# A change to a kernel

A Trainium2 kernel in raw Bass. Each change is traced through the code before it is run; then its result is given, and at the end why.

## The inputs

From the reference program:

~~~python
kernel_name = 'mk_macaron_d1_jaxref_r4_bab598'
_drawn_inputs = setup_inputs
def setup_inputs(seed: int=0):
    np.random.seed(seed)
    _w = jnp.asarray
    def _L0_attn_setup():
        import jax, jax.numpy as jnp
        import numpy as np
        import math
        HIDDEN = 512
        NUM_HEADS = 16
        HEAD_SIZE = HIDDEN // NUM_HEADS
        BATCH = 2
        SEQ = 512
        key = jax.random.key(seed)
        k_x, k_wq, k_bq, k_wo, k_bo = jax.random.split(key, 5)
        scale_in = 1.0 / math.sqrt(HIDDEN)
        return {'x': jax.random.normal(k_x, (BATCH, SEQ, HIDDEN), dtype=jnp.float32), 'Wqkv': jax.random.normal(k_wq, (HIDDEN, 3 * HIDDEN), dtype=jnp.float32) * scale_in, 'bqkv': jax.random.normal(k_bq, (3 * HIDDEN,), dtype=jnp.float32) * 0.01, 'Wo': jax.random.normal(k_wo, (HIDDEN, HIDDEN), dtype=jnp.float32) * scale_in, 'bo': jax.random.normal(k_bo, (HIDDEN,), dtype=jnp.float32) * 0.01}
    _L0_attn_in = _L0_attn_setup()
    def _L0_ffn_setup():
        import jax, jax.numpy as jnp
        import numpy as np
        B, S, D_IN, D_OUT = (4, 512, 512, 512)
        EPS = 1e-10
        key = jax.random.key(seed)
        kx, kw, kb = jax.random.split(key, 3)
        x = jax.random.normal(kx, (B, S, D_IN), dtype=jnp.float32)
        weight = jax.random.normal(kw, (D_OUT, D_IN), dtype=jnp.float32) * 0.02
        bias = jax.random.normal(kb, (D_OUT,), dtype=jnp.float32) * 0.02
        return {'x': x, 'weight': weight, 'bias': bias}
    _L0_ffn_in = _L0_ffn_setup()
    _d = {'L0_attn_x': _L0_attn_in['x'], 'L0_attn_Wqkv': _L0_attn_in['Wqkv'], 'L0_attn_bqkv': _L0_attn_in['bqkv'], 'L0_attn_Wo': _L0_attn_in['Wo'], 'L0_attn_bo': _L0_attn_in['bo'], 'L0_ffn_weight': _L0_ffn_in['weight'], 'L0_ffn_bias': _L0_ffn_in['bias']}
    _x0 = _d['L0_attn_x']
    _d['L0_attn_x'] = jax.random.normal(jax.random.fold_in(jax.random.key(seed), 1), (4, 1024, 512), dtype=_x0.dtype)
    del _x0
    return _d
def setup_inputs(seed=0):
    import zlib
    import numpy as np
    out = dict(_drawn_inputs(seed))
    spreads = {}
    factors = {'L0_attn_bqkv': 5.845, 'L0_attn_bo': 5.996}
    for name, (base, spread) in spreads.items():
        noise = np.random.default_rng([zlib.crc32(name.encode()), seed]).standard_normal(out[name].shape)
        drawn = base * np.exp(spread * noise) if base else spread * noise
        out[name] = jnp.asarray(drawn.astype(out[name].dtype))
    for name, factor in factors.items():
        out[name] = (out[name] * factor).astype(out[name].dtype)
    return out
~~~

## The kernel

This version passes the check below. Parts that the changes do not touch are left out, as marked.

~~~python
import itertools
from contextlib import ExitStack
import concourse.bass as bass
from concourse import mybir
F32 = mybir.dt.float32
F32R = mybir.dt.float32r
BF16 = mybir.dt.bfloat16
ALU = mybir.AluOpType
ACT = mybir.ActivationFunctionType
AX = mybir.AxisListType.X
P = 128
B, S, D = 4, 1024, 512
HEADS, HD = 16, 32
TILES = S // P
KC = D // P
GROUPS = HEADS // 4
CW = 512
CHUNKS = S // CW
QPC = CW // P
# ... lines 20 to 24 left out
HI, LO = 0, 1
K_, Q_ = 0, 1
# ... lines 27 to 30 left out
CHUNK_STEPS = [len(k) for k in KEYS]
STEPS = sum(CHUNK_STEPS)
NSTEP = STEPS * GROUPS
# ... lines 34 to 36 left out
VG = GROUPS - 1
HALF = CW // 2
# ... lines 39 to 42 left out
def diagonal(i):
    c, keys = step_of(i)
    return keys[0] >= QPC * c
def live(i):
    c, keys = step_of(i)
    return first_query(c, keys[0]) if len(keys) == 1 else P
# ... lines 49 to 103 stand in the diff
    "V.4 | A | X1.0",
# ... lines 105 to 175 stand in the diff
    " | | | ",
    "T1.0 | | | W W",
    "T1.1 F1.0 | | | W",
    "T1.2 F1.1 | | | W",
    "T1.3 F1.2",
# ... lines 181 to 198 left out
    [("QK", g, j) for g in (1, 2, 3) for j in (K_, Q_)] + [("WO", g) for g in range(KC)]
WAT = {w: n for n, w in enumerate(WEIGHTS)}
DIRECT = 6
RAW = 4
KEPT = 3
# ... lines 204 to 220 stand in the diff
        out = []
        for word in text.split():
            if word in nxt:
                u = next(nxt[word], None)
                if u is not None:
# ... lines 226 to 228 left out
            of = ended if kind in ("O", "T3", "F2", "X3") else values if kind == "V" else b + 1
            if kind in ("LV", "LO"):
                of = b
# ... lines 232 to 236 left out
    def rows(text, b, ended, values):
        parts = (text.split("|") + ["", "", ""])[:4]
        return [words(part, b, ended, values) for part in parts]
    slots = [Slot(-1, None, q, rows(text, -1, -1, 0)) for q, text in enumerate(HEAD_ROWS)]
    for b in range(B):
# ... lines 242 to 250 stand in the diff
    return slots
SLOTS = plan()
USES = [u for s in SLOTS for u in s.uses()]
assert len(USES) == len(set(USES))
SPLIT = {u: n for n, u in enumerate([u for s in SLOTS for kinds in ("T1 T2 T3", "P") for u in s.uses()
# ... lines 256 to 258 left out
TRANSPOSED = [u for u in USES if u[0] in ("T1", "T2", "T3")]
TURN = {u: n for n, u in enumerate(TRANSPOSED)}
# ... lines 261 to 264 left out
NORMALISED = [[u for u in s.uses() if u in TURN] for s in SLOTS[1:]] + [[]]
# ... lines 266 to 271 left out
SUM, TURNED, BIAS = ("setup", 0), [("setup", 1 + n) for n in range(KC)], ("setup", 1 + KC)
BY_ACT = (0, 2)
RING = 7
NPROB = 3
def homes():
    free, at, total = [0] * NPROB, [], None
# ... lines 278 to 296 left out
class Banks:
    def __init__(self):
        self.of, self.held, self.full, self.freed = {}, {}, {}, {}
        holder, at, full, freed = [None] * RING, 0, 0, 0
# ... lines 301 to 306 left out
                holder[at % RING] = (u, i)
                at += 1
        def use(u):
            nonlocal full, freed
            take(u, 4 if u[0] == "A" else 1)
# ... lines 312 to 318 stand in the diff
            use(("setup", k))
        for s in SLOTS:
            if s.step is not None:
                take(("S", s.b, s.step), 4)
            for u in s.uses():
                use(u)
BANKS = Banks()
def macaron_kernel(nc, x, wqkv, bqkv, wo, bo, wf, bf, out):
    with ExitStack() as ctx:
        def sb(name, shape, dt=F32):
            return ctx.enter_context(nc.sbuf_tensor(name, shape, dt))
        def sem(name):
            return ctx.enter_context(nc.semaphore(name))
# ... lines 332 to 337 left out
        hn = sb("hn", [P, 2, D])
        v = sb("v", [P, TILES, D])
        vx = sb("vx", [P, TILES, P])
        kT = [sb(f"kT{n}", [P, 2, S], F32R) for n in range(2)]
        qT = sb("qT", [P, 3, 2, CW], F32R)
        mneg = sb("mneg", [P, CHUNKS, CW], F32R)
# ... lines 344 to 350 stand in the diff
        onesr = sb("onesr", [P, P], F32R)
        hb = sb("hb", [P, D])
        bo2 = sb("bo2", [P, D])
        bqk = sb("bqk", [P, 3 * KC])
        small = sb("small", [P, 8])
        asum = sb("asum", [P, KC])
        st6 = sb("st6", [P, 3, 2, 6])
        mv = sb("mv", [P, 3, TILES, 2])
        ve = sb("ve", [P, 3, TILES])
        rstd = sb("rstd", [P, 3, TILES])
# ... lines 361 to 364 left out
        xscr = nc.dram_tensor("residual_scratch", [B, S, D], F32, kind="Internal").ap()
        bank = [ctx.enter_context(nc.psum_tensor(f"bank{n}", [P, CW], F32)) for n in range(8)]
        accv = bank[7]
        ring_full, ring_free, v_done = sem("ring_full"), sem("ring_free"), sem("v_done")
        hi_done = sem("hi_done")
# ... lines 370 to 375 stand in the diff
        o_hi, o_split = sem("o_hi"), sem("o_split")
        w_hi, w_split = sem("w_hi"), sem("w_split")
        w_raw = [sem(f"w_raw{n}") for n in range(RAW)]
        w_kept = [sem(f"w_kept{n}") for n in range(len(WEIGHTS))]
        wqk_in, wv_in, wo_in = [sem(f"wqk_in{j}") for j in range(2)], sem("wv_in"), sem("wo_in")
        st_done = [sem(f"st_done{n}") for n in range(3)]
# ... lines 382 to 387 stand in the diff
        x_in = [sem(f"x_in{t}") for t in range(NX)]
        x_out = [sem(f"x_out{t}") for t in range(NX)]
        mrow_in = [sem(f"mrow_in{c}") for c in range(CHUNKS)]
        set_wf, set_wo, set_b, set_bqk = [sem(f"set_wf{n}") for n in range(KC)], sem("set_wo"), sem("set_b"), sem("set_bqk")
        set_sum, set_sign, set_wfT, set_bias = sem("set_sum"), sem("set_sign"), sem("set_wfT"), sem("set_bias")
        set_pool, set_dve, set_hb = sem("set_pool"), sem("set_dve"), sem("set_hb")
        set_act = sem("set_act")
        def full(u):
            return BANKS.full[u]
        def freed(u, i=0):
            return BANKS.freed[u] + i + 1
        def psum(u, i=0):
            return bank[BANKS.of[u][i]][:, :]
# ... lines 401 to 404 left out
        def block_tiles(u):
            _, b, g, c, kc, tiles = u
            return [(j, r, HALF * j, CW if kc < c else P * (r + 1), 0 if kc < c else CW - P * r)
                    for j, r in enumerate(tiles)]
        def tile(b, t):
            return b * TILES + t + 1
        def group(b, g):
            return b * GROUPS + g + 1
        def step(b, n):
            return b * NSTEP + n
# ... lines 415 to 422 left out
        def last_step(u):
            _, b, g, c = u
            return step(b, STEPS * g + (STEPS if c else CHUNK_STEPS[0]) - 1)
        def blocks(u):
# ... lines 427 to 429 left out
        def xw(kind, b, t):
            return ("X1" if kind in ("T1", "F1", "T2", "X1") else "X3", b, t)
        def x_tile(w):
            return xt[:, XAT[w] % NX, :]
        def loaded(w):
            return x_in[XAT[w] % NX], 16 * (XAT[w] // NX + 1)
# ... lines 436 to 441 left out
        def ended(u):
            return (group(u[1], u[2]) - 1) * CHUNKS + u[3]
        def before(b, g):
            return (b, g - 1) if g else (b - 1, GROUPS - 1)
        def query_piece(b, g, c):
            return qT[:, (group(b, g) * CHUNKS + c) % 3, :, :]
        def chunk(b, n):
            return o[:, (b * NCH + n) % NO, :]
        def output_runs(u):
            _, b, t = u
# ... lines 452 to 490 left out
        def _(sp):
# ... lines 492 to 497 left out
                sp.dma_start(x_tile(w), (x if kind == "X1" else xscr)[b, P * t:P * t + P, :])\
                    .then_inc(x_in[XAT[w] % NX], 16)
            def load_raw(n):
                w = WEIGHTS[n]
                if n >= RAW:
                    sp.wait_ge(w_split, n - RAW + 1)
                to = raw(n).rearrange("p (k n) -> p k n", k=KC) if w[0] == "QK" else raw(n)
                sp.dma_start(to, source(w)).then_inc(w_raw[n % RAW], 16)
            for n in range(KC):
                sp.dma_start(prob[:, 0, n, :], wf[P * n:P * n + P, :]).then_inc(set_wf[n], 16)
            sp.dma_start(bqk[:, :], bqkv.rearrange("(k p) -> p k", p=P), allow_slow_non_contiguous=True).then_inc(set_bqk, 16)
            load_x(("X1", 0, 0))
            sp.dma_start(v[:, 0:KC, :], wo.rearrange("(k p) n -> p k n", p=P)).then_inc(set_wo, 16)
            load_x(("X1", 0, 1))
            sp.dma_start(hb[:, :], bf.partition_broadcast(P)).then_inc(set_b, 16)
            load_raw(0)
            load_raw(1)
            sp.dma_start(bo2[:, :], bo.partition_broadcast(P)).then_inc(set_b, 16)
# ... lines 516 to 521 left out
            def keep(n):
                sp.wait_ge(w_split, n + 1)
                sp.dma_start(wscr[n], home(WEIGHTS[n]).bitcast(F32)).then_inc(w_kept[n], 16)
            def load_qk(u):
                _, b, g, j, _ = u
# ... lines 527 to 529 left out
                sp.wait_ge(w_kept[n], 16)
                sp.wait_ge(ring_full, full(u))
                sp.dma_start(wqk[:, j, :, :, :].rearrange("p l k n -> p l (k n)").bitcast(F32), wscr[n])\
                    .then_inc(wqk_in[j], 16)
            def rows(u):
# ... lines 535 to 540 stand in the diff
                    load_x(w)
                elif kind == "LO":
                    sp.wait_ge(ring_full, full(("V", b, TILES - 1)))
                    for g in range(KC):
                        sp.wait_ge(w_kept[WAT["WO", g]], 16)
                        sp.dma_start(wvo[:, :, g, :].bitcast(F32), wscr[WAT["WO", g]]).then_inc(wo_in, 16)
                elif kind == "LV":
                    sp.wait_ge(ring_full, full(("O", b - 1, TILES - 1)))
                    for k in range(KC):
                        sp.wait_ge(w_kept[WAT["WV", k]], 16)
                        sp.dma_start(wvo[:, :, k, :].bitcast(F32), wscr[WAT["WV", k]]).then_inc(wv_in, 16)
            def store(u):
                kind, b, t = u
                w = xw(kind, b, t)
                if kind == "T2":
                    sp.wait_ge(xb_done[1], tile(b, t))
                    sp.dma_start(xscr[b, P * t:P * t + P, :], x_tile(w)).then_inc(x_out[XAT[w] % NX], 16)
                else:
                    sp.wait_ge(ring_free, freed(u))
                    sp.dma_start(out[b, P * t:P * t + P, :], x_tile(w)).then_inc(x_out[XAT[w] % NX], 16)
            for k, s in enumerate(SLOTS):
# ... lines 562 to 564 left out
                for u in SLOTS[k - 1].uses() if k else []:
                    if u[0] == "F2":
                        store(u)
                for n in SLOTS[k - 1].weights if k else []:
                    keep(n)
                    if n + RAW < len(WEIGHTS):
# ... lines 571 to 579 stand in the diff
                if u[0] == "F2":
                    store(u)
            for n in range(NX):
                sp.wait_ge(x_out[n], 16 * len(XLOADS[n::NX]))
        @block.gpsimd
        def _(pool):
# ... lines 586 to 590 left out
            nc.gpsimd.affine_select(out=ident[:, :], in_=ident[:, :], compare_op=ALU.not_equal, fill=1.0, base=0,
                                    pattern=[[-1, P]], channel_multiplier=1).then_inc(set_pool, 1)
            nc.gpsimd.affine_select(out=mask[:, CW:CW + P], in_=mask[:, CW:CW + P], compare_op=ALU.is_ge, fill=NEG,
                                    base=0, pattern=[[-1, P]], channel_multiplier=1).then_inc(set_pool, 1)
# ... lines 595 to 611 stand in the diff
                to = x_tile(xw(kind, b, t))
                pool.wait_ge(hn_done, TURN[u] + 1)
                if (l, b, t) == (1, 0, 0):
                    pool.wait_ge(ring_free, freed(BIAS))
                nc.gpsimd.tensor_tensor(to, to, (bo2 if l == 1 else hb)[:, :], ALU.add).then_inc(xb_done[l], 1)
            def add(n):
                f = chunk_first(n)
                if n == f:
                    return
                if diagonal(n % STEPS):
                    pool.wait_ge(masked, diagonals(n))
                else:
                    pool.wait_ge(s_exp, 4 * n + 4)
                pool.wait_ge(value_done, f + 1)
                for j, (to, of) in enumerate(additions(n, slice(3, 4))):
                    if ADDED[n - 1]:
                        pool.wait_ge(added_pool, ADDED[n - 1] + j)
                    nc.gpsimd.tensor_tensor(to, to, of, ALU.add).then_inc(added_pool, 1)
            def split_output(u):
                _, b, t = u
                to = split_tile(u)
# ... lines 633 to 642 left out
            def first_rsqrt(k):
                for u in SLOTS[k].uses() if k < len(SLOTS) else []:
                    if u[0] == "T1":
                        rsqrt(u[1], 0, u[2])
            first_rsqrt(1)
            pool.wait_ge(set_b, 32)
            nc.gpsimd.tensor_scalar(hb[:, :], hb[:, :], 0.5, 0.0, ALU.mult, ALU.add).then_inc(set_hb, 1)
# ... lines 650 to 671 stand in the diff
                for u in NORMALISED[k]:
                    add_bias(u)
                if s.step is None:
                    residual_rsqrt(s)
# ... lines 676 to 678 left out
        def _(dve):
            wn, wt = prob[:, 0, :, :], prob[:, 1, :, :]
            for n in range(KC):
                dve.wait_ge(set_wf[n], 16)
                nc.vector.tensor_reduce(asum[:, n:n + 1], wn[:, n, :], AX, ALU.add, apply_absolute_value=True).then_inc(set_sum, 1)
            def thresholds():
                of = psum(SUM)[:, 0:1]
                dve.wait_ge(ring_full, full(SUM))
                nc.vector.tensor_scalar(small[:, 2:3], of, 0.5 / (D * D), 0.5 * EPS_FFN, ALU.mult, ALU.add).then_inc(set_dve, 1)
                nc.vector.tensor_scalar(small[:, 3:4], of, -0.5 / (D * D), -0.5 * EPS_FFN, ALU.mult, ALU.add).then_inc(set_dve, 1)
                nc.vector.tensor_scalar(small[:, 5:6], of, 0.5 / (D * D), None, ALU.mult).then_inc(ring_free, 1)
                dve.wait_ge(ring_free, freed(SUM))
# ... lines 691 to 697 left out
            def feedforward_weights():
                for n in range(KC):
                    if n not in BY_ACT:
                        dve.wait_ge(ring_full, full(TURNED[n]))
                        nc.vector.tensor_copy(wfT[:, n, :], psum(TURNED[n])).then_inc(ring_free, 1)
            def output_bias():
                dve.wait_ge(set_bias, 1)
                dve.wait_ge(set_b, 32)
                nc.vector.tensor_tensor(bo2[:, :], psum(BIAS), bo2[:, :], ALU.add).then_inc(ring_free, 1)
            def stats(w, l):
                _, b, t = w
                s = st6[:, l, t % 2, :]
# ... lines 710 to 730 stand in the diff
                    i = nc.vector.tensor_tensor(dst, src, hi.bitcast(F32), ALU.subtract)
                else:
                    i = nc.vector.scalar_tensor_tensor(dst, src, first[0], hi.bitcast(F32), first[1], ALU.subtract)
                i.then_inc(ring_free, 1)
            def residual(u, l):
                kind, b, t = u
                dve.wait_ge(ring_full, full(u))
                to = x_tile(xw(kind, b, t))
                if l == 1:
                    dve.wait_ge(*loaded(xw(kind, b, t)))
                    nc.vector.tensor_tensor(to, psum(u), to, ALU.add).then_inc(ring_free, 1)
                else:
                    dve.wait_ge(xb_done[l], tile(b, t))
                    nc.vector.scalar_tensor_tensor(to, psum(u), small[:, 5:6], to, ALU.mult, ALU.add).then_inc(ring_free, 1)
            def maximum(u):
                _, b, g, c, kc, _ = u
                dve.wait_ge(ring_full, full(u))
                for h in range(4):
# ... lines 749 to 751 left out
                    for j, r, at, n, off in block_tiles(u):
                        of, to = psum(u, h)[:, at:at + n], mst[:, c + kc, 4 * h + r:4 * h + r + 1]
# ... lines 754 to 762 left out
            def add(n):
                f = chunk_first(n)
                if n == f:
                    return
                if diagonal(n % STEPS):
                    dve.wait_ge(masked, diagonals(n))
                else:
                    dve.wait_ge(s_exp, 4 * n + 3)
                dve.wait_ge(value_done, f + 1)
                for j, (to, of) in enumerate(additions(n, slice(0, 3))):
# ... lines 773 to 786 stand in the diff
                    maximum(u)
                elif kind == "P":
                    _, b, g, j, c = u
                    to = query_piece(b, g, c) if j == Q_ else kT[g % 2][:, :, CW * c:CW * c + CW]
# ... lines 791 to 796 stand in the diff
                elif kind in ("T1", "T3"):
                    to = split_tile(taker(u))
                    low(u, to[:, LO, :, :], blocks(u), to[:, HI, :, :])
                elif kind in ("F1", "O", "F2"):
                    residual(u, {"F1": 0, "O": 1, "F2": 2}[kind])
            first_stats(-1)
            thresholds()
# ... lines 804 to 828 stand in the diff
                for u in s.uses():
                    if u[0] in ("F1", "O"):
                        dve.wait_ge(ring_free, freed(u))
                        stats(xw(*u), 1 if u[0] == "F1" else 2)
# ... lines 833 to 835 left out
        def _(act):
            act.wait_ge(set_pool, 6)
            nc.scalar.activation(small[:, 6:7], ones[:, 0:1], ACT.Exp).then_inc(set_act, 1)
            nc.scalar.activation(small[:, 7:8], ones[:, 0:1], ACT.Identity).then_inc(set_act, 1)
            act.wait_ge(set_bqk, 16)
            for n in range(KC):
                nc.scalar.activation(o[:, 0, P * n:P * n + P], ones[:, :], ACT.Identity, scale=0.0,
                                     bias=bqk[:, 2 * KC + n:2 * KC + n + 1]).then_inc(set_act, 1)
            for n in BY_ACT:
                act.wait_ge(ring_full, full(TURNED[n]))
                nc.scalar.activation(wfT[:, n, :], psum(TURNED[n]), ACT.Identity).then_inc(set_wfT, 1)
            def high(u):
                kind, b = u[0], u[1]
                act.wait_ge(ring_full, full(u))
                if kind == "P":
                    _, b, g, j, c = u
                    to = query_piece(b, g, c) if j == Q_ else kT[g % 2][:, :, CW * c:CW * c + CW]
                    i = nc.scalar.activation(to[:, HI, :], psum(u), ACT.Identity,
                                             bias=bias_of(j, g))
                elif kind == "T2":
                    i = nc.scalar.activation(hT[:, HI, :, P * u[2]:P * u[2] + P], blocks(u), ACT.Identity)
                else:
                    at = HAT[taker(u)]
                    if at >= 2:
                        act.wait_ge(ring_full, full(HEAVY[at - 2]))
                    i = nc.scalar.activation(split_tile(taker(u))[:, HI, :, :], blocks(u), ACT.Identity)
                i.then_inc(hi_done, 1)
            def keep_values(u):
                _, b, t = u
                act.wait_ge(ring_full, full(u))
                if b and t == 0:
                    act.wait_ge(value_done, step(b - 1, STEPS * VG))
                parts = v_parts(b)
                for at, to in parts:
                    i = nc.scalar.activation(to[:, t, :], psum(u)[:, at], ACT.Identity)
                i.then_inc(v_done, 1)
            def row(u):
# ... lines 873 to 879 stand in the diff
                elif at == NO - RAW - 2 * (KEPT - 1):
                    for w in range(DIRECT, len(WEIGHTS)):
                        act.wait_ge(w_kept[w], 16)
                act.wait_ge(value_done, step(b, g * STEPS + (STEPS if c else CHUNK_STEPS[0])))
                nc.scalar.activation(chunk(b, CHUNKS * g + c), accv[:, :], ACT.Identity).then_inc(accv_free, 1)
            def high_weights(n):
                act.wait_ge(w_raw[n % RAW], 16 * (n // RAW + 1))
# ... lines 887 to 898 stand in the diff
            def exponentials(b, n):
                off = live(n % STEPS)
                at = step(b, n)
                held = [m for m in range(at) if HOME[m] == HOME[at]][-1:]
# ... lines 903 to 909 stand in the diff
                        act.wait_ge(added_pool, ADDED[m])
                for h in range(4):
                    nc.scalar.activation(prob[:, HOME[at], h, off:CW], psum(("S", b, n), h)[:, off:CW], ACT.Exp, scale=SCALE)\
                        .then_inc(s_exp, 1)
            for k, s in enumerate(SLOTS):
                b = s.b
                if s.step is not None:
                    act.wait_ge(s_full, step(b, s.step) + 1)
# ... lines 918 to 921 left out
                    elif i == 0 and step(b, s.step):
                        evacuate(*before(b, g), 1)
                elif (b, s.row) == (B, 0):
                    evacuate(B - 1, GROUPS - 1, 1)
# ... lines 926 to 937 stand in the diff
                    elif u[0] == "V":
                        keep_values(u)
                for n in s.weights:
                    high_weights(n)
        @block.tensor
        def _(pe):
            def bank_free(u, i=0):
# ... lines 945 to 947 left out
                if w in [TURNED[n] for n in BY_ACT]:
                    pe.wait_ge(set_wfT, BY_ACT.index(TURNED.index(w)) + 1)
                elif w[0] == "S":
                    pe.wait_ge(s_exp, 4 * step(w[1], w[2]) + n + 1)
                elif w[0] == "V":
                    pe.wait_ge(v_done, VALUES[w] + 1)
                elif w[0] == "A":
# ... lines 955 to 960 stand in the diff
            for n in range(KC):
                pe.wait_ge(set_sum, n + 1)
                m = nc.tensor.matmul(psum(SUM)[:, 0:1], ones[:, :], asum[:, n:n + 1], start=(n == 0), stop=(n == KC - 1))
            m.then_inc(ring_full, 1)
            for n in range(KC):
# ... lines 966 to 972 left out
                for k in range(KC):
                    m = nc.tensor.transpose(psum(TURNED[k])[:, P * n:P * n + P], prob[:, 1, n, P * k:P * k + P], ident[:, :])
                    if n == KC - 1:
                        m.then_inc(ring_full, 1)
            pe.wait_ge(set_pool, 7)
            def products(u, left, right):
# ... lines 979 to 981 left out
                m.then_inc(ring_full, 1)
            def use(u):
# ... lines 984 to 986 left out
                if kind in ("T1", "T2", "T3"):
                    t = u[2]
                    pe.wait_ge(hn_done, TURN[u] + 1)
# ... lines 990 to 1017 left out
                elif kind == "P":
                    _, b, g, j, c = u
                    if g == 0:
                        pe.wait_ge(ring_free, freed(("T2", b, QPC * c + QPC - 1)))
# ... lines 1022 to 1026 left out
                elif kind == "A":
                    _, b, g, c, kc, _ = u
                    pe.wait_ge(ring_free, freed(("P", b, g, Q_, c)))
                    if kc:
                        pe.wait_ge(ring_free, freed(("P", b, g, K_, kc)))
                    for j, r, at, keys, _ in block_tiles(u):
                        n = max(HALF, keys)
                        for h in range(4):
                            if j == 0:
                                bank_free(u, h)
                            row = slice(HD * h, HD * h + HD)
# ... lines 1038 to 1040 left out
                    m.then_inc(ring_full, 1)
                elif kind == "M":
                    _, b, g, c = u
                    if c == 0:
                        pe.wait_ge(a_max, block_at(maxima(b, g, 0)[-1]))
                    else:
                        pe.wait_ge(mcol_done, group(b, g))
# ... lines 1048 to 1053 stand in the diff
                    for h in range(4):
                        m = nc.tensor.matmul(psum(u)[HD * h:HD * h + HD, :], ones[:, 0:HD], prob[:, HOME[chunk_first(n)], h, :],
                                             start=True, stop=True)
                    m.then_inc(ring_full, 1)
            def scores(b, n):
# ... lines 1059 to 1063 left out
                for term, (x, y) in enumerate(((HI, HI), (LO, HI), (HI, LO))):
                    for kb, off, at in parts:
                        for h in range(4):
                            if term == 0 and kb == keys[0]:
                                bank_free(u, h)
                            row = slice(HD * h, HD * h + HD)
# ... lines 1070 to 1074 left out
                for kb, off, at in parts:
                    for h in range(4):
                        row = slice(HD * h, HD * h + 1)
# ... lines 1078 to 1080 left out
            def values(b, n):
# ... lines 1082 to 1092 left out
                for j, kb in enumerate(keys):
                    off = first_query(c, kb)
                    of = off - HALF * j
# ... lines 1096 to 1131 left out
~~~

## The check

Each version is built for the chip and then run in the instruction-level simulator with its race detector on. The run must end, and the outputs must be finite and agree with the reference within bounds. A version can fail by a data race, a semaphore race, a deadlock, NaN or inf, wrong values, a read of memory that it has not written, or a refusal by the build. The simulator fills memory that was never written with NaN and refuses most reads of bytes that still belong to an earlier tile.

## Change 1, to the kernel above

~~~diff
--- before.py
+++ after.py
@@ -49,55 +49,57 @@
 DIAGONALS = [i for i in range(STEPS) if diagonal(i)]
 def maxima(b, g, c):
     return [("A", b, g, c, kc, tiles) for kc, tiles in QUERIES[c]]
+def direct(b, g):
+    return (b, g) == (B - 1, GROUPS - 1)
 def pieces(b, g):
     second = (Q_, K_) if g == 0 else (K_, Q_)
     return [("P", b, g, K_, 0), ("P", b, g, Q_, 0)] + [("P", b, g, j, 1) for j in second]
 GROUP0_ROWS = (
     "P | A | LO",
-    "C M P | A | X3.0",
+    "E M P | A | X3.0",
     "P | A | X3.1",
-    "O.0 | A | X3.2",
-    "C O.1 | A | X3.3",
-    "T3.0 O.2 | A",
-    "M F2.0 | A | X3.4",
+    "N O.0 | A | X3.2",
+    "E O.1 | A | X3.3",
+    "C T3.0 O.2 | A",
+    "N M F2.0 | A | X3.4",
     "T3.1 O.3 | A",
-    "T3.2 F2.1 | A | X3.5",
+    "C T3.2 F2.1 | A | X3.5",
     "F2.2 P | A",
 )
 GROUP1_ROWS = (
     "T3.3 P | A | X3.6",
-    "C M F2.3 P | A | X3.7",
+    "E M F2.3 P | A | X3.7",
     "P | A",
-    "O.4 | A",
-    "C O.5 | A",
-    "T3.4 O.6 | A",
-    "M F2.4 | A",
+    "N O.4 | A",
+    "E O.5 | A",
+    "C T3.4 O.6 | A",
+    "N M F2.4 | A",
     "T3.5 O.7 | A | X1.0",
-    "T3.6 F2.5 | A | LV X1.1",
+    "C T3.6 F2.5 | A | LV X1.1",
     "T3.7 F2.6 P | A | X1.2",
 )
 GROUP2_ROWS = (
     "T1.0 F2.7 P | A | X1.3",
-    "C M T1.1 F1.0 P | A | X1.4",
+    "E M T1.1 F1.0 P | A | X1.4",
     "T1.2 F1.1 P | A | X1.5",
-    "T1.3 F1.2 | A | X1.6",
-    "C T2.0 T1.4 F1.3 | A",
-    "T2.1 T1.5 F1.4 | A | X1.7",
-    "M T1.6 F1.5 | A",
+    "N T1.3 F1.2 | A | X1.6",
+    "E T2.0 T1.4 F1.3 | A",
+    "C T2.1 T1.5 F1.4 | A | X1.7",
+    "N M T1.6 F1.5 | A",
     "T2.2 T1.7 F1.6 | A",
-    "T2.3 F1.7 | A",
+    "C T2.3 F1.7 | A",
     "T2.4 P | A",
 )
 GROUP3_ROWS = (
     "T2.5 P | A",
-    "C M T2.6 V.0 | A",
+    "E M T2.6 V.0 | A",
     "T2.7 V.1 | A",
-    "P | A",
-    "C P | A",
-    "V.2 | A",
-    "M V.3 V.4 | A",
+    "N P | A",
+    "E P | A",
+    "C V.2 | A",
+    "N M V.3 V.4 | A",
     "V.5 | A",
-    "V.6 V.7 | A",
+    "C V.6 V.7 | A",
     "P | A",
 )
 FIRST_ROWS = (
@@ -105,71 +107,107 @@
     "M V.5 | A | X1.1 | W",
     "P | A | X1.2",
     "V.6 | A | X1.3 | W",
-    "C V.7 | A | X1.4",
+    "E V.7 | A | X1.4",
     "T1.0 | A | X1.5 | W",
-    "M F1.0 | A | X1.6",
+    "N M F1.0 | A | X1.6",
     "T1.1 | A | | W",
-    "F1.1 | A",
+    "C F1.1 | A",
     "T1.2 P | A",
 )
 FIRST_GROUP1_ROWS = (
     "F1.2 P | A",
-    "C M P | A",
+    "E M P | A",
     "T1.3 P | A",
-    "F1.3 | A",
-    "C T1.4 | A",
-    "F1.4 | A",
-    "M | A",
+    "N F1.3 | A",
+    "E T1.4 | A",
+    "C F1.4 | A",
+    "N M | A",
     "T1.5 | A",
-    "F1.5 | A",
+    "C F1.5 | A",
     "P | A",
 )
 FIRST_GROUP2_ROWS = (
     "P | A",
-    "C M T2.0 P | A",
+    "E M T2.0 P | A",
     "T2.1 T1.6 P | A | X1.7",
-    "F1.6 | A",
-    "C T2.2 | A",
-    "T2.3 T1.7 | A",
-    "M F1.7 | A",
+    "N F1.6 | A",
+    "E T2.2 | A",
+    "C T2.3 T1.7 | A",
+    "N M F1.7 | A",
     "T2.4 T2.5 | A",
-    "T2.6 T2.7 | A",
+    "C T2.6 T2.7 | A",
     "P | A",
 )
 FIRST_GROUP3_ROWS = (
     "P | A",
-    "C M V.0 | A",
+    "E M V.0 | A",
     "V.1 | A",
+    "N P | A",
+    "E P | A",
+    "C V.2 | A",
+    "N M V.3 V.4 | A",
+    "V.5 | A",
+    "C V.6 V.7 | A",
     "P | A",
-    "C P | A",
-    "V.2 | A",
-    "M V.3 V.4 | A",
-    "V.5 | A",
-    "V.6 V.7 | A",
+)
+LAST_GROUP0_ROWS = (
+    "P | A | LO",
+    "E M P | A | X3.0",
+    "P | A | X3.1",
+    "N O.0 | A | X3.2",
+    "E O.1 | A",
+    "C T3.0 O.2 | A | X3.3",
+    "N M F2.0 | A",
+    "T3.1 O.3 | A | X3.4",
+    "C F2.1 | A",
     "P | A",
 )
+LAST_GROUP1_ROWS = (
+    "P | A | X3.5",
+    "E M T3.2 P | A",
+    "F2.2 P | A | X3.6",
+    "N O.4 | A",
+    "E T3.3 O.5 | A | X3.7",
+    "C F2.3 | A",
+    "N M T3.4 O.6 | A",
+    "F2.4 | A",
+    "C T3.5 O.7 | A",
+    "P | A",
+)
+LAST_GROUP2_ROWS = (
+    "P | A",
+    "E M P | A",
+    "P | A",
+    "N F2.5 | A",
+    "E T3.6 | A",
+    "C F2.6 | A",
+    "N M | A",
+    " | A",
+    "C T3.7 | A",
+    " | A",
+)
 LAST_ROWS = (
-    " | A",
-    "C M | | X3.0",
+    "F2.7 | A",
+    "E M | | X3.0",
     " | | X3.1",
-    "C | | X3.2",
+    "N E | | X3.2",
     "O.0 | | X3.3",
-    "O.1",
+    "C O.1",
     "T3.0 O.2 | | X3.4",
     "T3.1 F2.0 O.3 | | X3.5",
     "T3.2 F2.1",
-    "T3.3 F2.2",
+    "T3.3",
 )
 TAIL_ROWS = (
-    "F2.3 | | X3.6",
-    "C | | X3.7",
+    "F2.2 | | X3.6",
+    "E F2.3 | | X3.7",
     "O.4",
     "O.5",
     "T3.4 O.6",
     "T3.5 O.7",
-    "T3.6 F2.4",
-    "T3.7 F2.5",
-    "F2.6",
+    "F2.4",
+    "T3.6 F2.5",
+    "T3.7 F2.6",
     "F2.7",
 )
 HEAD_ROWS = (
@@ -204,17 +242,19 @@
 class Slot:
     def __init__(self, b, step, row, rows):
         self.b, self.step, self.row = b, step, row
-        self.whole, self.blocks, self.loads, weights = rows
+        whole, self.blocks, self.loads, weights = rows
+        self.whole = [u for u in whole if u[0] != "N"]
+        self.inverses = [u for u in whole if u[0] == "N"]
         self.weights = [n for _, n in weights]
     def uses(self):
-        sums = [u for u in self.whole if u[0] == "C"]
-        return sums + self.blocks + [u for u in self.whole if u[0] != "C"]
+        sums = [u for u in self.whole if u[0] == "E"]
+        return sums + self.blocks + [u for u in self.whole if u[0] != "E"]
 def plan():
     nxt = {
         "P": iter([u for b in range(B) for g in range(GROUPS) for u in pieces(b, g)]),
         "A": iter([u for b in range(B) for g in range(GROUPS) for c in range(CHUNKS) for u in maxima(b, g, c)]),
-        **{kind: iter([(kind, b, g, c) for b in range(B) for g in range(GROUPS) for c in range(CHUNKS)])
-           for kind in ("M", "C")},
+        **{kind: iter([(kind, b, g, c) for b in range(B) for g in range(GROUPS) for c in range(CHUNKS)
+                       if kind in ("M", "E") or not direct(b, g)]) for kind in ("M", "E", "N", "C")},
         "W": iter([("W", n) for n in range(len(WEIGHTS))]),
     }
     def words(text, b, ended, values):
@@ -242,9 +282,11 @@
         if b == 0:
             texts = FIRST_ROWS + FIRST_GROUP1_ROWS + FIRST_GROUP2_ROWS + FIRST_GROUP3_ROWS
         else:
-            texts = GROUP0_ROWS + GROUP1_ROWS + GROUP2_ROWS + (LAST_ROWS if b == B - 1 else GROUP3_ROWS)
+            texts = GROUP0_ROWS + GROUP1_ROWS + GROUP2_ROWS + GROUP3_ROWS
+        if b == B - 1:
+            texts = LAST_GROUP0_ROWS + LAST_GROUP1_ROWS + LAST_GROUP2_ROWS + LAST_ROWS
         for n, text in enumerate(texts):
-            ended = b if b == B - 1 and n >= STEPS * VG else b - 1
+            ended = b if b == B - 1 and n > STEPS * VG else b - 1
             values = b if b == 0 and n < STEPS else b + 1
             slots.append(Slot(b, n, None, rows(text, b, ended, values)))
     slots += [Slot(B, None, q, rows(text, B, B - 1, B)) for q, text in enumerate(TAIL_ROWS)]
@@ -312,7 +354,7 @@
             if u != BIAS:
                 full += 1
                 self.full[u] = full
-            if u[0] not in ("A", "V", "M") and u not in [TURNED[n] for n in BY_ACT]:
+            if u[0] not in ("A", "V", "M", "E") and u not in [TURNED[n] for n in BY_ACT]:
                 self.freed[u] = freed
                 freed += len(self.of[u])
         for k in range(SETUP_USES):
@@ -344,7 +386,14 @@
         prob = sb("prob", [P, NPROB, 4, CW])
         o = sb("o", [P, NO, CW])
         masked_scores = sb("masked_scores", [P, 2, CW])
-        inverse = sb("inverse", [P, CW])
+        sums = sb("sums", [P, CW])
+        rall = sb("rall", [8, CW], F32R)
+        pick = sb("pick", [8, P], F32R)
+        scol = sb("scol", [P, 4 * QPC])
+        rcol = sb("rcol", [P, 4 * QPC])
+        rsplit = sb("rsplit", [P, 2, 4 * QPC], F32R)
+        nmean = sb("nmean", [P, 3, TILES])
+        shift = sb("shift", [P, 3, TILES])
         mask = sb("mask", [P, CW + P], BF16)
         ident = sb("ident", [P, P])
         ones = sb("ones", [P, P])
@@ -370,6 +419,8 @@
         s_full, s_exp = sem("s_full"), sem("s_exp")
         masked = sem("masked")
         a_max, row_done, inverse_done = sem("a_max"), sem("row_done"), sem("inverse_done")
+        sums_out, sums_in, rall_in, pick_set, piece_done = (sem("sums_out"), sem("sums_in"), sem("rall_in"), sem("pick_set"),
+                                                            sem("piece_done"))
         added, added_pool = sem("added"), sem("added_pool")
         accv_free = sem("accv_free")
         value_done = sem("value_done")
@@ -382,6 +433,7 @@
         mv_done = [sem(f"mv_done{n}") for n in range(3)]
         ve_done = [sem(f"ve_done{n}") for n in range(3)]
         rs_done = [sem(f"rs_done{n}") for n in range(3)]
+        shift_done = [sem(f"shift_done{n}") for n in range(3)]
         hn_done = sem("hn_done")
         xb_done = [sem(f"xb_done{n}") for n in range(3)]
         mcol_done = sem("mcol_done")
@@ -535,6 +587,19 @@
                 _, b, g, c = u
                 sp.wait_ge(row_done, ROWS[u] + 1)
                 sp.dma_start(mneg[0:P:HD, c, :].bitcast(F32), mrow[:, c, :].bitcast(F32)).then_inc(mrow_in[c], 16)
+            def sums_to_columns(u):
+                sp.wait_ge(sums_out, ended(u) + 1)
+                if ended(u):
+                    sp.wait_ge(inverse_done, 3 * ended(u) - 2)
+                sp.dma_start(scol[:, :], sums[0:P:HD, :].rearrange("h (j x) -> h j x", x=4 * QPC)).then_inc(sums_in, 16)
+            def inverse_rows(u):
+                _, b, g, c = u
+                sp.wait_ge(inverse_done, 3 * ended(u) + 3)
+                if ended(u):
+                    sp.wait_ge(ring_full, full(("C", b, g, c - 1) if c else ("C", *before(b, g), 1)))
+                for part in (HI, LO):
+                    sp.dma_start(rall[4 * part:4 * part + 4, :].bitcast(F32).rearrange("h (j x) -> h j x", x=4 * QPC),
+                                 rsplit[:, part, :].bitcast(F32)).then_inc(rall_in, 16)
             def load(w):
                 kind, b = w[0], w[1]
                 if kind in ("X1", "X3"):
@@ -571,9 +636,13 @@
                         load_raw(n + RAW)
                 for w in s.loads:
                     load(w)
+                for u in s.inverses:
+                    inverse_rows(u)
                 for u in s.uses():
                     if u[0] == "M":
                         rows(u)
+                    elif u[0] == "E" and not direct(u[1], u[2]):
+                        sums_to_columns(u)
                     elif u[0] == "P" and u[4] == CHUNKS - 1:
                         load_qk(u)
             for u in SLOTS[-1].uses():
@@ -595,17 +664,26 @@
             pool.wait_ge(set_pool, 6)
             nc.gpsimd.memset(onesr[:, :].bitcast(F32), 1.0).then_inc(set_pool, 1)
             pool.wait_ge(set_pool, 7)
+            nc.gpsimd.memset(pick[:, :].bitcast(F32), 0.0).then_inc(pick_set, 1)
+            for part in (HI, LO):
+                pool.wait_ge(pick_set, part + 1)
+                to = pick[:, :].rearrange("p (h n) -> p h n", h=4)
+                nc.gpsimd.affine_select(out=to, in_=to.bitcast(F32), compare_op=ALU.not_equal, fill=1.0, base=-4 * part,
+                                        pattern=[[-1, 4], [0, HD]], channel_multiplier=1).then_inc(pick_set, 1)
             def weights(n):
                 to = home(WEIGHTS[n])
                 pool.wait_ge(w_hi, n + 1)
                 nc.gpsimd.tensor_tensor(to[:, LO, :], raw(n), to[:, HI, :].bitcast(F32), ALU.subtract).then_inc(w_split, 1)
             def rsqrt(b, l, t):
-                pool.wait_ge(mv_done[l], tile(b, t))
+                pool.wait_ge(mv_done[l], 2 * tile(b, t))
                 nc.gpsimd.tensor_scalar(ve[:, l, t:t + 1], mv[:, l, t, 1:2], 1.0, EPS_LN, ALU.mult, ALU.add)\
                     .then_inc(ve_done[l], 1)
                 pool.wait_ge(ve_done[l], tile(b, t))
                 nc.gpsimd.tensor_tensor(rstd[:, l, t:t + 1], ve[:, l, t:t + 1], small[:, 4:5], ALU.pow)\
                     .then_inc(rs_done[l], 1)
+                pool.wait_ge(rs_done[l], tile(b, t))
+                nc.gpsimd.tensor_tensor(shift[:, l, t:t + 1], nmean[:, l, t:t + 1], rstd[:, l, t:t + 1], ALU.mult)\
+                    .then_inc(shift_done[l], 1)
             def add_bias(u):
                 kind, b, t = u
                 l = int(kind[1]) - 1
@@ -650,22 +728,22 @@
             pool.wait_ge(set_hb, 1)
             for k, s in enumerate(SLOTS):
                 after = SLOTS[k + 1] if k + 1 < len(SLOTS) else None
+                if s.step is not None and step(s.b, s.step):
+                    add(step(s.b, s.step) - 1)
+                elif (s.b, s.row) == (B, 0):
+                    add(B * NSTEP - 1)
                 if k and SLOTS[k - 1].step is not None:
                     residual_rsqrt(SLOTS[k - 1])
                 first_rsqrt(k + 2 if s.step is None else k + 1)
                 if s.step is not None:
                     i = s.step % STEPS
                     n = step(s.b, s.step)
-                    if n:
-                        add(n - 1)
                     if diagonal(i):
                         at, m = live(i), len(step_of(i)[1])
                         part = prob[:, HOME[n], :, at:at + m * P].rearrange("p h (m q) -> p h m q", m=m)
                         pool.wait_ge(s_exp, 4 * n + 4)
                         nc.gpsimd.affine_select(out=part, in_=part, compare_op=ALU.is_ge, fill=0.0, base=0,
                                                 pattern=[[0, 4], [0, m], [1, P]], channel_multiplier=-1).then_inc(masked, 1)
-                if (s.b, s.row) == (B, 0):
-                    add(B * NSTEP - 1)
                 for u in after.uses() if after is not None else []:
                     if u[0] == "O":
                         split_output(u)
@@ -710,21 +788,14 @@
                 nc.vector.bn_stats(s, x_tile(w)).then_inc(st_done[l], 1)
                 dve.wait_ge(st_done[l], tile(b, t))
                 nc.vector.bn_aggr(mv[:, l, t, :], s).then_inc(mv_done[l], 1)
+                dve.wait_ge(mv_done[l], 2 * tile(b, t) - 1)
+                nc.vector.tensor_scalar(nmean[:, l, t:t + 1], mv[:, l, t, 0:1], -1.0, None, ALU.mult).then_inc(mv_done[l], 1)
             def first_stats(k):
                 for u in SLOTS[k + 2].uses() if k + 2 < len(SLOTS) else []:
                     if u[0] == "T1":
                         w = xw(*u)
                         dve.wait_ge(*loaded(w))
                         stats(w, 0)
-            def normal(u):
-                kind, b, t = u
-                l = int(kind[1]) - 1
-                k = TURN[u]
-                if k >= 2:
-                    dve.wait_ge(ring_full, full(TRANSPOSED[k - 2]))
-                dve.wait_ge(rs_done[l], tile(b, t))
-                nc.vector.tensor_scalar(hn[:, k % 2, :], x_tile(xw(kind, b, t)), mv[:, l, t, 0:1], rstd[:, l, t:t + 1],
-                                        ALU.subtract, ALU.mult).then_inc(hn_done, 1)
             def low(u, dst, src, hi, first=None):
                 dve.wait_ge(hi_done, split(u))
                 if first is None:
@@ -773,14 +844,35 @@
                     if ADDED[n - 1]:
                         dve.wait_ge(added, ADDED[n - 1] + j)
                     nc.vector.tensor_tensor(to, to, of, ALU.add).then_inc(added, 1)
+            def inverse(u):
+                at = 3 * ended(u)
+                dve.wait_ge(sums_in, 16 * ended(u) + 16)
+                nc.vector.reciprocal(rcol[:, :], scol[:, :]).then_inc(inverse_done, 1)
+                if ended(u):
+                    dve.wait_ge(rall_in, 32 * ended(u))
+                dve.wait_ge(inverse_done, at + 1)
+                nc.vector.tensor_copy(rsplit[:, HI, :], rcol[:, :]).then_inc(inverse_done, 1)
+                dve.wait_ge(inverse_done, at + 2)
+                nc.vector.tensor_tensor(rsplit[:, LO, :], rcol[:, :], rsplit[:, HI, :].bitcast(F32), ALU.subtract)\
+                    .then_inc(inverse_done, 1)
             def scaled(u):
                 _, b, g, c = u
                 dve.wait_ge(ring_full, full(u))
-                nc.vector.reciprocal(inverse[:, :], psum(u)).then_inc(inverse_done, 1)
-                dve.wait_ge(inverse_done, ended(u) + 1)
                 dve.wait_ge(accv_free, ended(u) + 1)
                 of = chunk(b, CHUNKS * g + c)
-                nc.vector.tensor_tensor(of, of, inverse[:, :], ALU.mult).then_inc(ring_free, 1)
+                nc.vector.tensor_tensor(of, of, psum(u), ALU.mult).then_inc(ring_free, 1)
+            def over_sums(u):
+                _, b, g, c = u
+                dve.wait_ge(ring_full, full(u))
+                dve.wait_ge(accv_free, ended(u) + 1)
+                for r in range(QPC):
+                    at = slice(P * r, P * r + P)
+                    of = chunk(b, CHUNKS * g + c)[:, at]
+                    if c:
+                        dve.wait_ge(piece_done, r + 1)
+                    nc.vector.reciprocal(sums[:, at], psum(u)[:, at]).then_inc(inverse_done, 1)
+                    dve.wait_ge(inverse_done, 3 * ended(("E", b, g, 0)) + QPC * c + r + 1)
+                    nc.vector.tensor_tensor(of, of, sums[:, at], ALU.mult).then_inc(piece_done, 1)
             def use(u):
                 kind, b = u[0], u[1]
                 if kind == "A":
@@ -791,6 +883,8 @@
                     low(u, to[:, LO, :], psum(u), to[:, HI, :], (bias_of(j, g), ALU.add))
                 elif kind == "C":
                     scaled(u)
+                elif kind == "E" and direct(u[1], u[2]):
+                    over_sums(u)
                 elif kind == "T2":
                     at = slice(P * u[2], P * u[2] + P)
                     low(u, hT[:, LO, :, at], blocks(u), hT[:, HI, :, at])
@@ -804,25 +898,17 @@
             signs()
             for k, s in enumerate(SLOTS):
                 if k == 0:
-                    for u in NORMALISED[0]:
-                        normal(u)
                     feedforward_weights()
                     output_bias()
                 if s.step is None:
                     first_stats(k)
-                if s.step is not None and step(s.b, s.step):
-                    add(step(s.b, s.step) - 1)
-                elif (s.b, s.row) == (B, 0):
-                    add(B * NSTEP - 1)
-                if s.step is None and k > 1:
-                    for u in NORMALISED[k]:
-                        normal(u)
+                for u in s.inverses:
+                    inverse(u)
                 for u in s.uses():
                     if u not in PRODUCTS:
                         use(u)
-                if s.step is not None or k == 1:
-                    for u in NORMALISED[k]:
-                        normal(u)
+                if s.step is not None:
+                    add(step(s.b, s.step))
                 for u in s.uses():
                     if u in PRODUCTS:
                         use(u)
@@ -873,7 +959,7 @@
                 act.wait_ge(ring_full, full(u))
                 nc.scalar.activation(mrow[:, u[3], :], psum(u)[0:4 * QPC, 0:P], ACT.Identity, scale=-1.0).then_inc(row_done, 1)
             def evacuate(b, g, c):
-                at = ended(("C", b, g, c))
+                at = ended(("E", b, g, c))
                 if at >= NO:
                     pb, pn = (at - NO) // NCH, (at - NO) % NCH
                     act.wait_ge(o_split, pb * TILES + QPC * (pn % CHUNKS + 1))
@@ -887,12 +973,32 @@
                 if n >= DIRECT + KEPT:
                     act.wait_ge(w_kept[n - KEPT], 16)
                 nc.scalar.activation(home(WEIGHTS[n])[:, HI, :], raw(n), ACT.Identity).then_inc(w_hi, 1)
+            def sums_away(u):
+                act.wait_ge(ring_full, full(u))
+                if ended(u):
+                    act.wait_ge(sums_in, 16 * ended(u))
+                nc.scalar.activation(sums[:, :], psum(u), ACT.Identity).then_inc(sums_out, 1)
+            def normal(u):
+                kind, b, t = u
+                l = int(kind[1]) - 1
+                k = TURN[u]
+                if k >= 2:
+                    act.wait_ge(ring_full, full(TRANSPOSED[k - 2]))
+                if l == 0:
+                    act.wait_ge(*loaded(xw(kind, b, t)))
+                act.wait_ge(shift_done[l], tile(b, t))
+                nc.scalar.activation(hn[:, k % 2, :], x_tile(xw(kind, b, t)), ACT.Identity, bias=shift[:, l, t:t + 1],
+                                     scale=rstd[:, l, t:t + 1]).then_inc(hn_done, 1)
             def high_output(u):
                 _, b, t = u
                 at = HAT[u]
                 if at >= 2:
                     act.wait_ge(ring_full, full(HEAVY[at - 2]))
-                act.wait_ge(ring_free, freed(("C", b, GROUPS - 1, t // QPC)))
+                if direct(b, GROUPS - 1):
+                    act.wait_ge(ring_free, freed(("C", b, GROUPS - 2, t // QPC)))
+                    act.wait_ge(piece_done, t + 1)
+                else:
+                    act.wait_ge(ring_free, freed(("C", b, GROUPS - 1, t // QPC)))
                 for g, n, of in output_runs(u):
                     i = nc.scalar.activation(split_tile(u)[:, HI, g:g + n, :], of, ACT.Identity)
                 i.then_inc(o_hi, 1)
@@ -903,7 +1009,7 @@
                 for m in held:
                     if chunk_first(m) == m:
                         i = m % STEPS
-                        act.wait_ge(ring_full, full(("C", m // NSTEP, m % NSTEP // STEPS, 1 if i else 0)))
+                        act.wait_ge(ring_full, full(("E", m // NSTEP, m % NSTEP // STEPS, 1 if i else 0)))
                     else:
                         act.wait_ge(value_done, m + 1)
                         act.wait_ge(added, ADDED[m])
@@ -926,12 +1032,16 @@
                 for u in s.uses():
                     if u[0] == "M":
                         row(u)
+                    elif u[0] == "E" and not direct(u[1], u[2]):
+                        sums_away(u)
                 for u in s.uses():
                     if u[0] in ("T1", "T2", "T3"):
                         high(u)
                 for u in (SLOTS[k + 1].uses() if k + 1 < len(SLOTS) else []):
                     if u[0] == "O":
                         high_output(u)
+                for u in NORMALISED[k]:
+                    normal(u)
                 for u in s.uses():
                     if u[0] == "P":
                         high(u)
@@ -955,6 +1065,10 @@
                     pe.wait_ge(a_max, block_at(w, n))
                 elif w[0] == "M":
                     pe.wait_ge(row_done, ROWS[w] + 1)
+                elif w[0] == "E" and direct(w[1], w[2]):
+                    pe.wait_ge(piece_done, QPC * w[3] + QPC)
+                elif w[0] == "E":
+                    pe.wait_ge(sums_out, ended(w) + 1)
                 else:
                     pe.wait_ge(ring_free, freed(w, n))
             pe.wait_ge(set_pool, 6)
@@ -1048,6 +1162,10 @@
                     nc.tensor.transpose(psum(u)[0:4 * QPC, 0:P], mst[:, 0, :] if c == 0 else mcol[:, :], ident[:, :])\
                         .then_inc(ring_full, 1)
                 elif kind == "C":
+                    pe.wait_ge(pick_set, 3)
+                    pe.wait_ge(rall_in, 32 * (ended(u) + 1))
+                    nc.tensor.matmul(psum(u), pick[:, :], rall[:, :], start=True, stop=True).then_inc(ring_full, 1)
+                elif kind == "E":
                     n = last_step(u)
                     pe.wait_ge(added, ADDED[n])
                     pe.wait_ge(added_pool, ADDED[n])
~~~

### Trace

1. Hunks in order.
 - Rows and `plan`: old `C` splits into `E` (sum), `N` (inverse) and `C` (broadcast); `direct` marks b=3, g=3; new last-batch rows; `ended` boundary 30.
 - `Banks`: `E` leaves `freed`.
 - Buffers: `inverse` goes; `sums`, `rall`, `pick`, `scol`, `rcol`, `rsplit`, `nmean`, `shift` come. Eight semaphores come.
 - SP: `sums_to_columns`, `inverse_rows`.
 - Pool: `pick` fill, `shift`, `add` moved to the slot start.
 - DVE: `nmean`, `inverse`, `over_sums`, shorter `scaled`; `normal` goes, `add` moves a slot earlier.
 - ACT: `sums_away`, `normal`, new waits in `high_output` and `exponentials`.
 - PE: bank waits for `E`, new `C` matmul.

2. Do the iterators match the words? `E`: 7 in batch 0, 8+8, then 8 in batch 3 and 1 in the tail: 32. `N`: 7+8+8+7=30. `C`: 7+8+8+7=30. The filter drops two direct chunks from N and C, so 30 is right. `E` #29 stands in LAST row 1, its `N` in row 3, its `C` in row 5; direct `E` #30 is in row 3 and #31 in tail row 1. In the last batch, X3, O, T3 and F2 each appear 0..7 for b=2; F2.7 is at n=30 and `n > 30` is false, so it still names b=2. X3.0 at n=31 names b=3. These agree.

3. Sums to columns. `sums[0:P:HD, :]` is 4 rows of 512, viewed [4,32,16]; `scol` is [128,16]; both 2048 elements, and later dims stay inside a partition, as the Trainium skill's SBUF page demands. Differing shapes with equal counts already occur in `mneg[0:P:HD, c, :]` from a [16,128] source. Back: `rsplit[:, part, :]` to `rall[4*part:4*part+4]`, the same order, so column 16j+x of head h returns to its place.

4. Does `pick` select right? The affine value is p - 4·part - h; where it is 0, fill 1. Row 4·part+h is 1 over columns 32h..32h+31. The product is hi+lo of head h on its 32 partitions. `pick_set` goes 1, 2, 3 and PE waits 3; all 8 rows are written by the memset first. `rall` rows 0-7 are both filled before `rall_in` reaches 32(e+1).

5. Reuse, for e=0, 1, 29.
 - `sums`: ACT waits `sums_in` 16e (none, 16, 464), so the earlier DMA has landed.
 - `scol`: SP waits `inverse_done` 3e-2 (1 at e=1, 85 at e=29), which is the earlier reciprocal.
 - `rsplit`: DVE waits `rall_in` 32e before overwriting.
 - `rall`: SP waits `ring_full` of the previous `C`.
 - `rcol`: may the e=1 reciprocal overtake the e=0 subtract's read? SP ran `inverse_rows(0)`, waiting 3, before it issued the DMA for e=1 (N row 6, next E row 1 of the following group), so `sums_in` carries that order. Closed.

6. Could full DMA counts mix? Two DMAs share `rall_in`, but the wait is for both, and the next pair is issued only after DVE has waited for 32e. Each wait is met only by finished pairs.

7. Direct chunks. `over_sums` first writes `sums` after DVE has passed `inverse(29)`, which waited `sums_in` 480, so the last DMA read is finished. `inverse_done` stands at 90; the waits are 90+4c+r+1: 91..94, 95..98, and the increments match. At c=1, `piece_done` r+1 covers the earlier multiply's read. The E bank is released at `piece_done` 4c+4. `high_output` for t waits `piece_done` t+1, which is exactly chunk t//4, piece t%4; groups 0..2 are covered by `freed(("C", b, 2, t // 4))`, C #28 at row 8 and C #29 at row 5, before O.0 and O.4.

8. Is the order of `ring_free` increments still the order of `freed`? `C` is now first in the whole words of its row, after the E and A that do not count. DVE does it in the non-product pass if `PRODUCTS` excludes it; the `PRODUCTS` lines are left out. Direct E adds nothing to `ring_free`, consistent with the `Banks` tuple.

9. LayerNorm. DVE makes `mv_done` rise by 2 per tile: bn_aggr 2t-1, nmean 2t. The inner DVE wait is 2·tile-1 and Pool waits 2·tile. Pool then waits `rs_done` before `shift`. ACT waits `shift_done`, for l=0 also the load. x·rstd - mean·rstd is the old value.
 Does dropping DVE's `rs_done` wait expose `mv` or `nmean` next batch? DVE's `low` for each T waits `hi_done`, behind `ring_full`, behind `hn_done`, behind `shift_done`; hence Pool's read precedes. `shift` and `rstd` rewritten by Pool: `add_bias` waited `hn_done`. `hn` halves wait for transpose k-2.

10. Schedule of normals. T in slot k+1 is normalised in ACT slot k. O.0 LAST row 4, T3.0 row 6: statistics at slot 4, rsqrt in Pool slot 5, normal in ACT slot 5. Tail O.5 slot 3 to T3.5 slot 5: rsqrt at the end of Pool slot 3, normal in ACT slot 4. Rows with two T (T2.0 T1.4, then T2.1 T1.5) make normal(T2.1) need T2.0, an earlier word in the current PE slot. No cycle shows.

11. Moved `add`. DVE add(n) now sits in slot n before the products. It needs `masked` for n: Pool slot n first does add(n-1), the rsqrts of slot n-1 (statistics done on DVE) and first_rsqrt(k+1), then masks after `s_exp` 4n+4. Nothing there needs DVE slot n. With n=f+1 it needs values(n-1) from PE; were that issued behind scores whose banks wait for slot n products, a cycle would close. The PE main loop is left out, so nothing printed proves such a cycle. `prob` of f is released to ACT only by full E, after both `added` waits.

12. Space: -2048, then +2048+2048+512+64+64+128+96+96, net about 3.0 KB; the total cannot be formed because `NX`, `NO` and other sizes are left out. The Trainium skill gives 256 semaphores per core, of which some are reserved; eight more is small growth. GpSimd's new operands are all SBUF, and DVE's `scaled` has one PSUM input.

13. Weighing: every new buffer has a writer ahead of its reader and a reuse wait. The riskiest new access is DVE writing `sums` in `over_sums` after ACT and DMA used it, closed by `dve.wait_ge(sums_in, 16 * ended(u) + 16)` in `inverse(29)`. The remaining doubt is a cycle through the earlier `add`. The forecast is a pass.

Verdict before the run: it passes the check (chance of passing: 77 in 100).

### Result

The version passed the check.

## Why change 1 passed

A near version deadlocked:

~~~text
DeadlockException: Deadlock detected!
simulate(): machine quiescent with 8 timeline(s) still parked — deadlock:
  Core 0: SP waits for PL, PL waits for ACT, ACT waits for PE, PE waits for SP.
  Core 0: SP is stuck at I-172 (DMACopy, kernel.py:576): w_split (Sem122) is 14 and must be >= 15. PL I-1028 (TensorTensor, kernel.py:676) would add 1, but PL is stuck at it; 1 more instruction would add to it.
  Core 0: PL is stuck at I-1028 (TensorTensor, kernel.py:676): w_hi (Sem121) is 14 and must be >= 15. ACT I-6191 (Activation, kernel.py:975) would add 1, but comes 3 instructions after I-6187, where ACT is stuck; 1 more instruction would add to it.
[cut]
~~~

From that version to this one:

~~~diff
--- before.py
+++ after.py
@@ -109,5 +109,5 @@
     "V.6 | A | X1.3 | W",
     "E V.7 | A | X1.4",
-    "C T1.0 | A | X1.5 | W",
+    "T1.0 | A | X1.5 | W",
     "N M F1.0 | A | X1.6",
     "T1.1 | A | | W",
~~~

The simulator accepts this version because every `C` word comes after its `N` word. In the first batch the rows read `"E V.7 | A | X1.4"`, `"T1.0 | A | X1.5 | W"`, `"N M F1.0 | A | X1.6"`, then `"C F1.1 | A"`: rows 4, 5, 6 and 8.

The near version had one extra word, `"C T1.0 | A | X1.5 | W"`. The iterator then hands `C` 0 to row 5, one row before `N` 0, and every later `C` word takes the next chunk, but for the last, which gets none.

In row 5 PE meets `pe.wait_ge(rall_in, 32 * (ended(u) + 1))`, that is 32. Only `inverse_rows` in SP's row 6 raises it. Before that, SP runs `keep` for row 5's weight and waits `w_split` 15. Pool waits `w_hi` 15. ACT would add it in `high_weights`, but stands three instructions earlier, likely on the transpose `T1.0`, which PE has not issued. That is the printed ring SP, PL, ACT, PE.

A second ring exists in the code: DVE's `scaled` in row 5 precedes `inverse` in row 6 (not run alone). The rule, from code and message, is that with these in-order queues a producer's row must not come after its consumer's where something ahead of the producer on its engine waits, directly or through other engines, for work at or behind the consumer.

On a chip. No chip run of this version is shown, and a pass in the simulator leaves that open.

The trace in hindsight. The forecast was right. Step 2 comes closest to deciding it: its counts of 32 `E`, 30 `N` and 30 `C` recount correctly, and the one `C` word too many of the near version would give 31. But it follows the order `E`, `N`, `C` only for chunk 29 (rows 1, 3, 5). The first batch's chunk 0 (rows 4, 6, 8), whose `C` the near version took in row 5, is not traced, and step 13 names `sums` as the riskiest access instead. Step 8 rests on the left-out `PRODUCTS` lines and step 11 on the left-out PE loop; step 12's total could not be formed. The pass settles all three for the simulator and build, including the feared cycle through the earlier `add`.

To carry over. When a schedule table splits one operation into stages drawn from separate iterators, check for every chunk, first batch included, that each stage's row comes after the row of the stage it waits for. Equal totals alone do not show that.
